# A change to a kernel

A Trainium2 kernel in raw Bass. Each change is traced through the code before it is run; then its result is given, and at the end why.

## The inputs

The reference program's inputs, by name, type and shape:

~~~text
x: float32 [2, 1024, 2048]
ctx_4096: float32 [2, 2048, 2048]
L0_xattn_x1_scale: float32 [1]
L0_xattn_x1_zp: float32 [1]
L0_xattn_x2_scale: float32 [1]
L0_xattn_x2_zp: float32 [1]
L0_ffn_weight_q3: int8 [131072, 12]
L0_ffn_weight_norm: float32 [131072, 1]
L0_ffn_bias: float32 [2048]
~~~

## The kernel

This version passes the check below. Parts that the changes do not touch are left out, as marked.

~~~python
import concourse.bass as bass
from concourse import mybir
from contextlib import ExitStack
P = 128
B, M, D = 2, 1024, 2048
N = 512
NC = D // N
T = D // P
RT = M // P
NT = B * RT
I = 4
G = NT // I
H1 = B * NC * RT // I
GROUP = 32
BYTES = D * 3 // 8
BP = BYTES // P
EPS = 1e-5
RSQRT_SEED = float(0x5F3759DF)
ROUND = 12582912.0
NEWTON = 3
XL = 7 + 3 * NEWTON
COPIES = 32
YL = 7 + 3 * NEWTON
UNITS = T // 2
WPREP = 3
DVE_SUMS = WPREP + 1
def build(nc, x, ctx, s1, z1, s2, z2, wq, wn, bias, out):
    fp32, fp16, i32, i16, u8 = (mybir.dt.float32, mybir.dt.float16, mybir.dt.int32,
                                mybir.dt.int16, mybir.dt.uint8)
    ALU = mybir.AluOpType
    ACT = mybir.ActivationFunctionType
    AX = mybir.AxisListType
    x_rows = x.rearrange("b m n -> (b m) n")
    out_rows = out.rearrange("b m n -> (b m) n")
    x1_rows = nc.dram_tensor("x1_scratch", [NT * P, D], fp32, kind="Internal").ap()
    stack = ExitStack()
    with stack:
        def sb(name, shape, dt):
            return stack.enter_context(nc.sbuf_tensor(name, shape, dt))
        def sem(name):
            return stack.enter_context(nc.semaphore(name))
        W = sb("W", [P, NC, 2, T, N], fp16)
        u2 = W[:, 1]
        def u1T_rows(b, r, half):
            rows_ = W[:, NC - 1 - b].rearrange("p a t n -> p (a t n)")
            if half is None:
                return rows_[:, bass.ds(r * D, D)]
            return rows_[:, bass.ds(r * D + half * (D // 2), D // 2)]
# ... lines 49 to 59 left out
        def y_parts(g, i):
            return full_h if isinstance(g, int) and g == 0 and i % 2 == 1 else rows
        resid = sb("resid", [P, I, N], fp32)
        misc = sb("misc", [P, D], fp32)
# ... lines 64 to 96 left out
        acc = [stack.enter_context(nc.psum_tensor(f"acc{i}", [P, N], fp32)) for i in range(I)]
        tpA = stack.enter_context(nc.psum_tensor("tpA", [P, 2 * N], fp16))
        tpB = stack.enter_context(nc.psum_tensor("tpB", [P, 2 * N], fp16))
        tp = [tpA, tpB]
        psC = stack.enter_context(nc.psum_tensor("psC", [P, N], fp32))
        tpW = stack.enter_context(nc.psum_tensor("tpW", [P, 2 * N], fp16))
# ... lines 103 to 122 left out
        ctx_rounded = sem("ctx_rounded")
        u2_ready = sem("u2_ready")
        col_link = sem("col_link")
        colpart_ready = sem("colpart_ready")
# ... lines 127 to 158 left out
        def tiles_before(h, i):
            return I * h + i + 1
        @block.sync
        def _(sp):
            def load_resid(h, i):
                if h < H1:
                    s, j = h // 2, h % 2
                    n, c = RT * (s // NC) + I * j + i, s % NC
                    src = x_rows[n * P:(n + 1) * P, c * N:(c + 1) * N]
                else:
                    g, c = (h - H1) // NC, (h - H1) % NC
                    src = x1_rows[(I * g + i) * P:(I * g + i + 1) * P, c * N:(c + 1) * N]
                if h > 0:
                    sp.wait_ge(stored[i], 16 * h)
                sp.dma_start(resid[:, i], src).then_inc(resid_loaded[i], 16)
            def load_ahead(h, i):
                if i == 0:
                    load_resid(h, 3)
                elif h + 1 < H1 + G * NC:
                    load_resid(h + 1, i - 1)
            def store_x1(h, i):
                s, j = h // 2, h % 2
                n, c = RT * (s // NC) + I * j + i, s % NC
                sp.wait_ge(tile_done, tiles_before(h, i))
                sp.dma_start(x1_rows[n * P:(n + 1) * P, c * N:(c + 1) * N], resid[:, i]).then_inc(stored[i], 16)
            def load_y0(i):
                if i == 0:
                    sp.wait_ge(acc_ready, RT * NC)
                    for n in range(I):
                        sp.wait_ge(stored[n], 16 * RT)
                sp.dma_start(y0_in[:, i], x1_rows[i * P:(i + 1) * P, :]).then_inc(y0_loaded[i], 16)
            def load_x1(g, i):
                y = g * I + i
                if isinstance(g, int) and g == 1 and i < 2:
                    sp.wait_ge(wl_ready, NC * UNITS)
                else:
                    sp.wait_ge(yl_ready, y - 1)
                sp.dma_start(y_in[i % 2], x1_rows[bass.ds(y * P, P), :]).then_inc(x1_loaded[i % 2], 16)
            def load_weights(c):
                if isinstance(c, int) and c == 0:
                    sp.wait_ge(amax_ready, 1)
                else:
                    sp.wait_ge(code_link, 16 * c)
                sp.dma_start(bytes_in, wq_chunks[:, bass.ds(c * NC, NC), :]).then_inc(bytes_loaded, 16)
                sp.dma_start(norms_in[:, :, :], wn_chunks[:, bass.ds(c * NC, NC), :]).then_inc(norms_loaded, 16)
# ... lines 204 to 215 left out
            def next_x(m):
                sp.wait_ge(x_rounded, m - 3)
                sp.dma_start(x_in[:, m % 4], x_rows[m * P:(m + 1) * P, :]).then_inc(x_loaded[m % 4], 16)
# ... lines 219 to 243 left out
            def step2(g, c, last_c, last_g, weights=False):
# ... lines 245 to 247 left out
                for i in range(I):
# ... lines 249 to 257 left out
                    elif last_c:
                        n, cc, j, hh = g * I + (I + i - 1), 0, i - 1, h + 1
                    else:
                        n, cc, j, hh = g * I + (i - 1), c + 1, i - 1, h + 1
                    if not (last_g and last_c and i > 0):
# ... lines 263 to 272 left out
                load_x1(g + 1, 1)
                with sp.Fori(0, NC - 1) as c:
                    step2(g, c, False, False)
                step2(g, NC - 1, True, False)
            with sp.Fori(0, NC - 1) as c:
                step2(G - 1, c, False, True)
            step2(G - 1, NC - 1, True, True)
            for i in range(I):
                sp.wait_ge(stored[i], 16 * (H1 + G * NC))
        @block.gpsimd
        def _(pool):
            pool.memset(ones_h[:, :], 1.0).then_inc(const_set, 1)
            pool.memset(ident_h[:, :], 0.0).then_inc(ident_clear, 1)
            pool.memset(ident_f[:, :], 0.0).then_inc(ident_clear, 1)
            pool.wait_ge(ident_clear, 2)
            for m in (ident_h, ident_f):
                pool.affine_select(out=m[:, :], in_=m[:, :], compare_op=ALU.not_equal, fill=1.0, base=0,
                                   pattern=[[-1, P]], channel_multiplier=1).then_inc(const_set, 1)
            pool.wait_ge(amax_ready, 1)
            pool.partition_all_reduce(gmax, amax, P, bass.bass_isa.ReduceOp.max).then_inc(gmax_ready, 1)
        @block.scalar
        def _(act):
            def load_ctx(v):
                b, c, q = v // 16, v // 4 % NC, v % 4
                load_ctx_at(2 + v % 2, b * D + q * 4 * P, c * N)
            def load_ctx_at(slot, row, col):
                src = ctx_rows[bass.ds(row, 4 * P), bass.ds(col, N)]
                act.dma_start(ctx_in[:, slot].rearrange("p (t n) -> p t n", t=4),
                              src.rearrange("(t p) n -> p t n", p=P)).then_inc(ctx_loaded[slot], 16)
            def load_x(pair, a):
                slot = 2 * (pair % 2) + a
                act.dma_start(x_in[:, slot], x_rows[(pair * 2 + a) * P:(pair * 2 + a + 1) * P, :]).then_inc(x_loaded[slot], 16)
            def round_ctx(vp, a):
                v = vp * 2 + a
                if isinstance(vp, int) and vp < 2:
                    slot = (v + 2) % 4
                    act.wait_ge(ctx_loaded[slot], 16)
                else:
                    slot = 2 + a
                    act.wait_ge(ctx_loaded[slot], vp * 16)
                if not (isinstance(v, int) and v == 0):
                    act.wait_ge(u2_ready, v)
                act.activation(ctx_q, ctx_in[:, slot], ACT.Relu, bias=par[:, 3:4], scale=inv2).then_inc(ctx_rounded, 1)
            def round_x(pair, a, load):
                m, slot = pair * 2 + a, 2 * (pair % 2) + a
                act.wait_ge(x_loaded[slot], 16 * (pair // 2 + 1))
                act.wait_ge(xstat_link, pair * XL + XL)
                if not (isinstance(m, int) and m == 0):
                    act.wait_ge(u1_ready, m)
                act.activation(x_q, x_in[:, slot], ACT.Relu, bias=small[:, 6, a:a + 1],
                               scale=small[:, 5, a:a + 1]).then_inc(x_rounded, 1)
                if load is not None:
                    act.wait_ge(x_rounded, m + 1)
                    load_x(load, a)
            def transposed_x(pair, slot, b):
                m = pair * 2 + slot
                for a in range(2):
                    act.wait_ge(u1T_done, m * 2 + (a + 1))
                    act.activation(u1T_rows(b, m - RT * b, a), tp[a][:, :], ACT.Copy).then_inc(u1T_ready, 1)
            def shift_rows(s):
                act.wait_ge(colsum_done, s + 1)
                act.activation(shift, psC[0:2 * COPIES, :], ACT.Copy, scale=d1c[0:2 * COPIES]).then_inc(shift_high, 1)
            def weights_prep(c):
                act.wait_ge(normsT_done, c + 1)
                act.wait_ge(bytesT_done, c + 1)
                act.wait_ge(wscale_link, 5)
                act.activation(scaled, psC[:, :], ACT.Copy, scale=wscale).then_inc(scaled_ready, 1)
                for w, (bank, half) in enumerate(((tpB, 0), (tpW, 1))):
                    act.activation(words[:, w].bitcast(fp32), bank[:, half * N:(half + 1) * N], ACT.Copy,
                                   scale=65536.0).then_inc(top_ready, 1)
            def weights_high(n, c, t, src):
                act.wait_ge(wf_ready, n + 1)
                act.activation(W[:, c, 0, bass.ds(t, 2), :], src, ACT.Copy).then_inc(wh_ready, 1)
            def y_high(g, i):
                y = g * I + i
                if isinstance(g, int) and g == 0:
                    src = y0_in[:, i]
                    act.wait_ge(y0_loaded[i], 16)
                else:
                    src = y_in[i % 2]
                    act.wait_ge(x1_loaded[i % 2], g * 32 + (16 * (i // 2) - 16))
                if isinstance(g, int) and g == 0:
                    act.wait_ge(ystat_link, YL)
                else:
                    act.wait_ge(ystat_link, y * YL - 2 * YL)
                if not (isinstance(g, int) and g == 0):
                    act.wait_ge(yT_done, y * 4 - 2)
                    act.wait_ge(yl_ready, y)
                elif y >= 2:
                    act.wait_ge(yT_done, y * 4 - 6)
                    act.wait_ge(yl_ready, y - 1)
                else:
                    act.wait_ge(u1T_done, 2 * NT)
                    act.wait_ge(u2_ready, 4 * B * NC)
                act.activation(y_parts(g, i)[:, 0], src, ACT.Identity, bias=small[:, 6, i:i + 1],
                               scale=small[:, 5, i:i + 1]).then_inc(yh_ready, 1)
            def transposed_y(y, i, part):
                for a in range(2):
                    act.wait_ge(yT_done, y * 4 + (2 * part + a + 1))
                    act.activation(yT[:, i, part, a * T // 2:(a + 1) * T // 2, :].rearrange("p t m -> p (t m)"),
                                   tpy[2 * part + a], ACT.Copy).then_inc(yT_ready, 1)
            ctx_rows = ctx.rearrange("b k n -> (b k) n")
            def ctx_unit(v):
                round_ctx(v // 2, v % 2)
                act.wait_ge(ctx_rounded, v + 1)
                load_ctx(v + 2)
            act.wait_ge(par_loaded, 64)
            act.activation(warm, par[:, 0:1], ACT.Relu)
            act.wait_ge(drv_ready, 1)
            round_ctx(0, 0)
            round_x(0, 0, None)
            round_ctx(0, 1)
            round_x(0, 1, None)
            transposed_x(0, 0, 0)
            transposed_x(0, 1, 0)
            round_x(1, 0, None)
            round_ctx(1, 0)
            round_x(1, 1, None)
            round_ctx(1, 1)
            shift_rows(0)
            transposed_x(1, 0, 0)
            transposed_x(1, 1, 0)
            round_x(2, 0, 4)
            round_x(2, 1, 4)
            ctx_unit(4)
            transposed_x(2, 0, 0)
            transposed_x(2, 1, 0)
            ctx_unit(5)
            round_x(3, 0, 5)
            round_x(3, 1, 5)
            transposed_x(3, 0, 0)
            transposed_x(3, 1, 0)
            ctx_unit(6)
            round_x(4, 0, 6)
            ctx_unit(7)
            round_x(4, 1, 6)
            for s in range(1, B * NC - 1):
                shift_rows(s)
                def step(j):
                    h = j + 2 * s
                    def ctx_step(a):
                        round_ctx(h + 2, a)
                        if isinstance(j, int):
                            if h + 3 >= 2 * B * NC:
                                return
                            now = nxt = (h + 3) // 2
                        else:
                            now, nxt = s + 1, s + 2
                        act.wait_ge(ctx_rounded, h * 2 + (a + 5))
                        row = [b * D + q * 4 * P for b, q in ((now // NC, 2 + a), (nxt // NC, a))]
                        col = [n % NC * N for n in (now, nxt)]
                        load_ctx_at(2 + a, j * (row[1] - row[0]) + row[0] if now != nxt else row[(h + 3) % 2 == 0],
                                    j * (col[1] - col[0]) + col[0])
                    ctx_step(0)
                    if s in (1, 2):
                        transposed_x(h + 2, 0, 1)
                        if h < 5:
                            round_x(h + 3, 0, h + 5 if h < 3 else None)
                        transposed_x(h + 2, 1, 1)
                    ctx_step(1)
                    if s in (1, 2) and h < 5:
                        round_x(h + 3, 1, h + 5 if h < 3 else None)
                    if s == 2 and j == 1:
                        weights_prep(0)
                    if s >= WPREP:
                        n = j + 2 * (s - WPREP)
                        weights_high(n, 0, n * 2, wf)
                if s in (1, 2, B * NC - 2):
                    for j in range(2):
                        step(j)
                else:
                    with act.Fori(0, 2) as j:
                        step(j)
            shift_rows(B * NC - 1)
            y_high(0, 0)
            act.wait_ge(shift_ready, B * NC)
            act.wait_ge(ctx_rounded, 4 * B * NC)
            y_high(0, 1)
            for i in range(I):
                transposed_y(i, i, 0)
                if i < I - 2:
                    y_high(0, i + 2)
                transposed_y(i, i, 1)
            def next_group(g):
                y_high(g + 1, 0)
                for i in range(I):
                    act.wait_ge(acc_ready, g * (I * NC) + (I * (H1 + NC - 1) + i + 1))
                    transposed_y(g * I + (I + i), i, 0)
                    if i < I - 1:
                        y_high(g + 1, i + 1)
                    transposed_y(g * I + (I + i), i, 1)
            def chunk_high(c):
                with act.Fori(0, UNITS // 2) as w:
                    for a in range(2):
                        weights_high(w * 2 + (c * UNITS + a), c, w * 4 + 2 * a, wf2[:, a])
            weights_prep(1)
            act.wait_ge(acc_ready, I * H1)
            chunk_high(1)
            with act.Fori(2, NC) as c:
                weights_prep(c)
                chunk_high(c)
            next_group(0)
            with act.Fori(1, G - 1) as g:
                next_group(g)
        @block.vector
        def _(dve):
            TS, TT, STT = nc.vector.tensor_scalar, nc.vector.tensor_tensor, nc.vector.scalar_tensor_tensor
            def rsqrt(cols, signal, base):
                v, y, t = small[:, 0, cols], small[:, 1, cols], small[:, 2, cols]
                TS(y.bitcast(i32), v.bitcast(i32), -0.5, RSQRT_SEED, ALU.mult, ALU.add).then_inc(signal, 1)
                for k in range(NEWTON):
                    dve.wait_ge(signal, base + (3 * k + 1))
                    TT(t, y, y, ALU.mult).then_inc(signal, 1)
                    dve.wait_ge(signal, base + (3 * k + 2))
                    STT(t, t, -0.5, v, ALU.mult, ALU.mult).then_inc(signal, 1)
                    dve.wait_ge(signal, base + (3 * k + 3))
                    STT(y, t, 1.5, y, ALU.add, ALU.mult).then_inc(signal, 1)
                dve.wait_ge(signal, base + (3 * NEWTON + 1))
            def x_partial(pair, a):
                slot = 2 * (pair % 2) + a
                dve.wait_ge(x_loaded[slot], 16 * (pair // 2 + 1))
                for c in range(NC):
                    last = nc.vector.bn_stats(bn_x[:, a, c, :], x_in[:, slot, c * N:(c + 1) * N])
                if a == 1:
                    last.then_inc(xstat_link, 1)
            def x_scale(pair):
                base = pair * XL
                if not (isinstance(pair, int) and pair == 0):
                    dve.wait_ge(x_rounded, pair * 2)
                dve.wait_ge(xstat_link, base + 1)
                nc.vector.memset(small[:, 4, :], EPS)
                for a in range(2):
                    last = nc.vector.bn_aggr(mv_x[:, a, :], bn_x[:, a].rearrange("p c k -> p (c k)"))
                last.then_inc(xstat_link, 1)
                dve.wait_ge(xstat_link, base + 2)
                TT(small[:, 0, 0:2], mv_x[:, :, 1], small[:, 4, 0:2], ALU.add).then_inc(xstat_link, 1)
                dve.wait_ge(xstat_link, base + 3)
                rsqrt(slice(0, 2), xstat_link, base + 3)
                TS(small[:, 5, 0:2], small[:, 1, 0:2], inv1, None, ALU.mult).then_inc(xstat_link, 1)
                dve.wait_ge(xstat_link, base + (5 + 3 * NEWTON))
                TT(small[:, 3, 0:2], mv_x[:, :, 0], small[:, 5, 0:2], ALU.mult).then_inc(xstat_link, 1)
                dve.wait_ge(xstat_link, base + (6 + 3 * NEWTON))
                TS(small[:, 6, 0:2], small[:, 3, 0:2], -1.0, par[:, 1:2], ALU.mult, ALU.add).then_inc(xstat_link, 1)
            def take_x(pair, slot):
                m = pair * 2 + slot
                dve.wait_ge(x_rounded, m + 1)
                if not (isinstance(m, int) and m < 2):
                    dve.wait_ge(u1T_done, m * 2 - 2)
                TS(rows[:, slot], x_q, 255.0, c1, ALU.min, ALU.subtract).then_inc(u1_ready, 1)
            def take_ctx(vp, slot, s, q):
                dve.wait_ge(ctx_rounded, vp * 2 + (slot + 1))
                if s >= 2:
                    dve.wait_ge(acc_ready, RT * (s - 1))
                TS(u2[:, s % 2, bass.ds(q * 4, 4), :], ctx_q.rearrange("p (t n) -> p t n", t=4),
                   255.0, c2, ALU.min, ALU.subtract).then_inc(u2_ready, 1)
            def sum_ctx(s, j):
                n = j + 2 * (s - DVE_SUMS)
                dve.wait_ge(u2_ready, s * 4 + (j * 2 + 2))
                if not (isinstance(n, int) and n == 0):
                    dve.wait_ge(colpart_ready, n)
                TT(coltmp, u2[:, s % 2, bass.ds(j * 8, 4), :], u2[:, s % 2, bass.ds(j * 8 + 4, 4), :],
                   ALU.add).then_inc(col_link, 1)
                dve.wait_ge(col_link, n * 2 + 1)
                TT(coltmp[:, 0:2], coltmp[:, 0:2], coltmp[:, 2:4], ALU.add).then_inc(col_link, 1)
                dve.wait_ge(col_link, n * 2 + 2)
                if s > DVE_SUMS:
                    dve.wait_ge(colsum_done, s)
                TT(colpart[:, j, :], coltmp[:, 0], coltmp[:, 1], ALU.add).then_inc(colpart_ready, 1)
            def shift_low(s):
                low = slice(COPIES, 2 * COPIES)
                dve.wait_ge(shift_high, s + 1)
                STT(shift[low], psC[low, :], d1c[low], shift[low], ALU.mult, ALU.subtract).then_inc(shift_ready, 1)
            def row_sums(b):
                dve.wait_ge(rowsum_done, RT * (b + 1))
                nc.vector.tensor_copy(rowsum[:, RT * b:RT * (b + 1)], sums[:, RT * b:RT * (b + 1)]).then_inc(rowsum_ready, 1)
            def finish_x1(h, i):
                dve.wait_ge(resid_loaded[i], h * 16 + 16)
                dve.wait_ge(acc_ready, h * I + (i + 1))
                STT(resid[:, i], acc[i][:, :], s12, resid[:, i], ALU.mult, ALU.add).then_inc(tile_done, 1)
            def y_partial(src, i, last_one):
                for c in range(NC):
                    last = nc.vector.bn_stats(bn_1[:, i, c, :], src[:, c * N:(c + 1) * N])
                if last_one:
                    last.then_inc(ystat_link, 1)
            def y_scale(tiles, base):
                cols = slice(tiles[0], tiles[-1] + 1)
                dve.wait_ge(ystat_link, base + 1)
                nc.vector.memset(small[:, 4, :], EPS)
                for i in tiles:
                    last = nc.vector.bn_aggr(mv_1[:, i, :], bn_1[:, i].rearrange("p c k -> p (c k)"))
                last.then_inc(ystat_link, 1)
                dve.wait_ge(ystat_link, base + 2)
                TT(small[:, 0, cols], mv_1[:, cols, 1], small[:, 4, cols], ALU.add).then_inc(ystat_link, 1)
                dve.wait_ge(ystat_link, base + 3)
                rsqrt(cols, ystat_link, base + 3)
                TT(small[:, 3, cols], mv_1[:, cols, 0], small[:, 1, cols], ALU.mult).then_inc(ystat_link, 1)
                nc.vector.tensor_copy(small[:, 5, cols], small[:, 1, cols]).then_inc(ystat_link, 1)
                dve.wait_ge(ystat_link, base + (6 + 3 * NEWTON))
                TS(small[:, 6, cols], small[:, 3, cols], -1.0, None, ALU.mult).then_inc(ystat_link, 1)
            def y_stats(g, i):
                dve.wait_ge(x1_loaded[i % 2], g * 32 + (16 * (i // 2) - 16))
                y_partial(y_in[i % 2], i, True)
                y_scale((i,), g * (I * YL) + (i - 3) * YL)
            def take_y(g, i):
                y = g * I + i
                dve.wait_ge(yh_ready, y + 1)
                src = y0_in[:, i] if isinstance(g, int) and g == 0 else y_in[i % 2]
                TS(src, src, small[:, 5, i:i + 1], small[:, 6, i:i + 1], ALU.mult, ALU.add).then_inc(y_ready, 1)
                dve.wait_ge(y_ready, y + 1)
                if not (isinstance(g, int) and g == 0):
                    dve.wait_ge(yT_done, y * 4)
                elif y >= 2:
                    dve.wait_ge(yT_done, y * 4 - 4)
                parts = y_parts(g, i)
                TT(parts[:, 1], src, parts[:, 0], ALU.subtract).then_inc(yl_ready, 1)
            def weights_in(c):
                dve.wait_ge(norms_loaded, c * 16 + 16)
                if not (isinstance(c, int) and c == 0):
                    dve.wait_ge(normsT_done, c)
                nc.vector.tensor_copy(
                    norms_2[:, :, :].rearrange("p o (k two) -> p (o k) two", two=2),
                    norms_in[:, :, :].rearrange("p o k -> p (o k)").unsqueeze(2).to_broadcast(
                        [P, NC * D // GROUP, 2])).then_inc(norms2_ready, 1)
                dve.wait_ge(bytes_loaded, c * 16 + 16)
                if not (isinstance(c, int) and c == 0):
                    dve.wait_ge(wl_ready, c * UNITS)
                nc.vector.tensor_copy(bytes_h, bytes_in).then_inc(bytesh_ready, 1)
            def weights_words(c):
                for w, (mid, low) in enumerate(((tpA[:, N:2 * N], tpA[:, 0:N]), (tpW[:, 0:N], tpB[:, N:2 * N]))):
                    dve.wait_ge(top_ready, c * 2 + 2)
                    wordf = words[:, w].bitcast(fp32)
                    STT(wordf, mid, 256.0, wordf, ALU.mult, ALU.add).then_inc(word_link, 1)
                    dve.wait_ge(word_link, c * 4 + (2 * w + 1))
                    STT(words[:, w], low, 1.0, wordf, ALU.mult, ALU.add).then_inc(word_link, 1)
            def weights_unit(n, c, word):
                dve.wait_ge(word_link, c * 4 + 4)
                if not (isinstance(n, int) and n == 0):
                    dve.wait_ge(wl_ready, n)
                    dve.wait_ge(code_link, n * 2)
                TS(codes[:, 0], words[:, word], 7, None, ALU.bitwise_and)
                TS(codes[:, 1], words[:, word], 3, 7, ALU.logical_shift_right, ALU.bitwise_and).then_inc(code_link, 1)
                dve.wait_ge(code_link, n * 2 + 1)
                TS(words[:, word], words[:, word], 6, None, ALU.logical_shift_right).then_inc(code_link, 1)
                dve.wait_ge(scaled_ready, c + 1)
                STT(wf, codes, -3.5, scaled.unsqueeze(1).to_broadcast([P, 2, N]), ALU.add, ALU.mult).then_inc(wf_ready, 1)
            def weights_low(n, c, t, src):
                dve.wait_ge(wh_ready, n + 1)
                TT(W[:, c, 1, bass.ds(t, 2), :], src, W[:, c, 0, bass.ds(t, 2), :], ALU.subtract).then_inc(wl_ready, 1)
# ... lines 621 to 634 left out
            def link(ins):
                links[0] += 1
                ins.then_inc(drv_link, 1)
                dve.wait_ge(drv_link, links[0])
            dve.wait_ge(par_loaded, 64)
            nc.vector.reciprocal(inv1, par[:, 0:1])
            nc.vector.reciprocal(inv2, par[:, 2:3])
            link(TT(s12, par[:, 0:1], par[:, 2:3], ALU.mult))
            for c_, z_ in ((c1, par[:, 1:2]), (c2, par[:, 3:4])):
                link(TS(c_, z_, 0.0, 255.0, ALU.max, ALU.min))
                link(TS(c_, c_, ROUND, None, ALU.add))
                link(TS(c_, c_, ROUND, None, ALU.subtract))
            TT(d2, c2, par[:, 3:4], ALU.subtract)
            link(TT(d1, c1, par[:, 1:2], ALU.subtract))
            TS(kd1, d1, float(D), None, ALU.mult)
            TT(s12d2, s12, d2, ALU.mult)
            TS(d1c, d1, 1.0 / COPIES, None, ALU.mult).then_inc(drv_ready, 1)
            dve.wait_ge(drv_ready, 1)
            x_partial(0, 0)
            x_partial(0, 1)
            x_scale(0)
            take_ctx(0, 0, 0, 0)
            take_x(0, 0)
            x_partial(1, 0)
            take_ctx(0, 1, 0, 1)
            take_x(0, 1)
            x_partial(1, 1)
            x_scale(1)
            take_x(1, 0)
            take_ctx(1, 0, 0, 2)
            x_partial(2, 0)
            take_x(1, 1)
            take_ctx(1, 1, 0, 3)
            x_partial(2, 1)
            x_scale(2)
            for s in range(B * NC):
                b, c = s // NC, s % NC
                shift_low(s)
                if s == WPREP:
                    weights_words(0)
                if s == NC + 1:
                    row_sums(1)
                def step(j):
                    h = j + 2 * s
                    def tile(i):
                        finish_x1(h, i)
                    n = j + 2 * (s - WPREP)
                    if s == 0 and j == 0:
                        tile(0)
                        take_x(2, 0)
                        tile(1)
                        x_partial(3, 0)
                        take_x(2, 1)
                        x_partial(3, 1)
                        take_ctx(2, 0, 1, 0)
                        x_scale(3)
                        take_ctx(2, 1, 1, 1)
                        tile(2)
                        take_x(3, 0)
                        x_partial(4, 0)
                        tile(3)
                        take_x(3, 1)
                        x_partial(4, 1)
                        x_scale(4)
                    elif s == 0:
                        tile(0)
                        take_ctx(3, 0, 1, 2)
                        tile(1)
                        take_x(4, 0)
                        take_ctx(3, 1, 1, 3)
                        tile(2)
                        x_partial(5, 0)
                        take_x(4, 1)
                        x_partial(5, 1)
                        tile(3)
                        x_scale(5)
                    elif s in (1, 2):
                        tile(0)
                        take_ctx(h + 2, 0, s + 1, j * 2)
                        if h == 5:
                            weights_in(0)
                        if h < 4:
                            x_partial(h + 4, 0)
                        tile(1)
                        if h < 5:
                            take_x(h + 3, 0)
                        take_ctx(h + 2, 1, s + 1, j * 2 + 1)
                        if h < 4:
                            x_partial(h + 4, 1)
                        tile(2)
                        if h < 5:
                            take_x(h + 3, 1)
                        tile(3)
                        if h < 4:
                            x_scale(h + 4)
                    elif s < B * NC - 1:
                        tile(0)
                        take_ctx(h + 2, 0, s + 1, j * 2)
                        if s > NC:
                            i = h - 2 * (NC + 1)
                            dve.wait_ge(y0_loaded[i], 16)
                            y_partial(y0_in[:, i], i, i == I - 1)
                        tile(1)
                        take_ctx(h + 2, 1, s + 1, j * 2 + 1)
                        sum_ctx(s + 1, j)
                        tile(2)
                        weights_unit(n, 0, (s - WPREP) // 2)
                        tile(3)
                        weights_low(n, 0, n * 2, wf)
                        if s == B * NC - 2 and j == 1:
                            y_scale(range(I), 0)
                    else:
                        for i in range(I):
                            tile(i)
                            if (j, i) in ((0, 0), (0, 2), (1, 0), (1, 1)):
                                take_y(0, 2 * j + (i + 1) // 2)
                            if (j, i) == (1, 2):
                                weights_in(1)
                if s < WPREP or s > NC:
                    for j in range(2):
                        step(j)
                else:
                    with dve.Fori(0, 2) as j:
                        step(j)
                if s == 0:
                    row_sums(0)
                    dve.wait_ge(normsall_loaded, 16)
                    nc.vector.tensor_reduce(out=amax, in_=norms_all, axis=AX.X, op=ALU.max,
                                            apply_absolute_value=True).then_inc(amax_ready, 1)
                if s == 1:
                    dve.wait_ge(gmax_ready, 1)
                    TS(wexp, gmax, 2.0 ** -100, 2.0 ** 100, ALU.max, ALU.min).then_inc(wscale_link, 1)
                    dve.wait_ge(wscale_link, 1)
                    TS(wexp.bitcast(i32), wexp.bitcast(i32), 0x7F800000, None, ALU.bitwise_and).then_inc(wscale_link, 1)
                    dve.wait_ge(wscale_link, 2)
                    nc.vector.reciprocal(wscale, wexp).then_inc(wscale_link, 1)
                    dve.wait_ge(wscale_link, 3)
                    TS(wscale, wscale, 2.0 / 7.0, None, ALU.mult).then_inc(wscale_link, 2)
            dve.wait_ge(rowsum_ready, B)
            TS(rowadd[:, :], rowsum[:, :], kd1, s12d2, ALU.add, ALU.mult).then_inc(rowadd_link, 1)
            dve.wait_ge(rowadd_link, 1)
            dve.wait_ge(bias_loaded, 16)
            def residual(h, i, n, c):
                dve.wait_ge(resid_loaded[i], h * 16 + 16)
                STT(resid[:, i], resid[:, i], rowadd[:, bass.ds(n, 1)], misc[:, bass.ds(c * N, N)],
                    ALU.add, ALU.add).then_inc(resid_ready, 1)
            def finish_out(h, i):
                dve.wait_ge(resid_ready, (h - H1) * I + (i + 1))
                dve.wait_ge(acc_ready, h * I + (i + 1))
                STT(resid[:, i], acc[i][:, :], wexp, resid[:, i], ALU.mult, ALU.add).then_inc(tile_done, 1)
            def step2(g, c):
                h = g * NC + c + H1
                for i in range(I):
                    residual(h, i, g * I + i, c)
                    finish_out(h, i)
            def last_step2(g):
                h = g * NC + (H1 + NC - 1)
                y_stats(g + 1, 2)
                for i in range(I):
                    residual(h, i, g * I + i, NC - 1)
                    finish_out(h, i)
                    if i < I - 1:
                        take_y(g + 1, i + 1)
                    if i == 1:
                        y_stats(g + 1, 3)
            def chunk_step(c):
                h = c + H1
                weights_words(c + 1)
                for u in range(UNITS):
                    weights_unit2(c, u)
                    if u > 0:
                        weights_low(c * UNITS + (UNITS + u - 1), c + 1, 2 * (u - 1), wf2[:, (u - 1) % 2])
                    if u in (2, 4, 7):
                        i = (2, 4, 7).index(u)
                        residual(h, i, i, c)
                        finish_out(h, i)
                weights_low(c * UNITS + (2 * UNITS - 1), c + 1, 2 * (UNITS - 1), wf2[:, 1])
                residual(h, I - 1, I - 1, c)
            with dve.Fori(0, NC - 2) as c:
                chunk_step(c)
                weights_in(c + 2)
                finish_out(c + H1, I - 1)
            chunk_step(NC - 2)
            y_stats(1, 0)
            finish_out(NC - 2 + H1, I - 1)
            take_y(1, 0)
            y_stats(1, 1)
            last_step2(0)
            with dve.Fori(1, G - 1) as g:
                y_stats(g + 1, 0)
                take_y(g + 1, 0)
                y_stats(g + 1, 1)
                with dve.Fori(0, NC - 1) as c:
                    step2(g, c)
                last_step2(g)
            with dve.Fori(0, NC) as c:
                step2(G - 1, c)
        @block.tensor
        def _(pe):
            def transpose_x(pair, slot):
                m = pair * 2 + slot
                pe.wait_ge(u1_ready, m + 1)
                for a in range(2):
                    if not (isinstance(m, int) and m == 0):
                        pe.wait_ge(u1T_ready, m * 2 + (a - 1))
                    for t in range(T // 2):
                        k = a * T // 2 + t
                        last = nc.tensor.transpose(tp[a][:, t * P:(t + 1) * P],
                                                   rows[:, slot, k * P:(k + 1) * P], ident_h[:, :])
                    last.then_inc(u1T_done, 1)
            def transpose_y(g, i):
                y = g * I + i
                for part, ready in enumerate((yh_ready, yl_ready)):
                    pe.wait_ge(ready, y + 1)
                    for a in range(2):
                        if not (isinstance(y, int) and y == 0):
                            pe.wait_ge(yT_ready, y * 4 + (2 * part + a - 3))
                        for t in range(T // 2):
                            k = a * T // 2 + t
                            last = nc.tensor.transpose(tpy[2 * part + a][:, t * P:(t + 1) * P],
                                                       y_parts(g, i)[:, part, k:D:T], ident_h[:, :])
                        last.then_inc(yT_done, 1)
            def transpose_weights(c):
                pe.wait_ge(norms2_ready, c + 1)
                for o in range(NC):
                    last = nc.tensor.transpose(psC[:, o * P:(o + 1) * P], norms_2[:, o, :], ident_f[:, :])
                last.then_inc(normsT_done, 1)
                pe.wait_ge(bytesh_ready, c + 1)
                for k in range(BP):
                    bank, half = ((tpA, 0), (tpA, 1), (tpB, 0), (tpB, 1), (tpW, 0), (tpW, 1))[k]
                    for o in range(NC):
                        last = nc.tensor.transpose(bank[:, half * N + o * P:half * N + (o + 1) * P],
                                                   bytes_h[:, o, k:BYTES:BP], ident_h[:, :])
                last.then_inc(bytesT_done, 1)
            y_turns = ((0, 1), (0, 3), (1, 1), (1, 2))
            def sum_slices(s, q0, q1):
                if s > 0:
                    pe.wait_ge(shift_ready, s)
                if s == WPREP:
                    pe.wait_ge(scaled_ready, 1)
                for t in range(4 * q0, 4 * q1):
                    last = nc.tensor.matmul(psC[:, :], ones_h[:, :], u2[:, s % 2, t, :], start=(t == 0), stop=(t == T - 1))
                if q1 == 4:
                    last.then_inc(colsum_done, 1)
            def sum_columns(s):
                pe.wait_ge(colpart_ready, 2 * (s - DVE_SUMS + 1))
                pe.wait_ge(shift_ready, s)
                for j in range(2):
                    last = nc.tensor.matmul(psC[:, :], ones_h[:, :], colpart[:, j, :], start=(j == 0), stop=(j == 1))
                last.then_inc(colsum_done, 1)
            def slices1(i, s, r, ts):
                for t in ts:
                    nc.tensor.matmul(acc[i][:, :], u1T_rows(s // NC, r, None)[:, t * P:(t + 1) * P],
                                     u2[:, s % 2, t, :], start=(t == 0), stop=False)
            def finish1(i, s, r):
                pe.wait_ge(shift_ready, s + 1)
                nc.tensor.matmul(acc[i][:, :], ones_h[0:2 * COPIES, :], shift, start=False, stop=True).then_inc(acc_ready, 1)
                if s % NC == 0:
                    b = s // NC
                    for t in range(T):
                        last = nc.tensor.matmul(sums[:, bass.ds(RT * b + r, 1)], u1T_rows(b, r, None)[:, t * P:(t + 1) * P],
                                                ones_h[:, 0:1], start=(t == 0), stop=(t == T - 1))
                    last.then_inc(rowsum_done, 1)
            def product1(h, i, s, j):
                b = s // NC
                if s % NC == 0:
                    pe.wait_ge(u1T_ready, (j * I + (RT * b + i + 1)) * 2)
                if not (isinstance(h, int) and h == 0):
                    pe.wait_ge(tile_done, h * I + (i + 1 - I))
                slices1(i, s, j * I + i, range(T))
                if i > 0:
                    if i == 1:
                        finish1(0, s, j * I)
                    finish1(i, s, j * I + i)
            def product2(h, i, y, c, first):
                if first:
                    pe.wait_ge(yT_ready, y * 4 + 4)
                pe.wait_ge(tile_done, h * I + (i + 1 - I))
                for t in range(T):
                    yh, yl = yT[:, i, 0, t, :], yT[:, i, 1, t, :]
                    wh, wl = W[:, c, 0, t, :], W[:, c, 1, t, :]
                    nc.tensor.matmul(acc[i][:, :], yh, wh, start=(t == 0), stop=False)
                    nc.tensor.matmul(acc[i][:, :], yh, wl, start=False, stop=False)
                    last = nc.tensor.matmul(acc[i][:, :], yl, wh, start=False, stop=(t == T - 1))
                last.then_inc(acc_ready, 1)
            pe.wait_ge(const_set, 3)
            for a in range(2):
                transpose_x(0, a)
            for q in range(4):
                pe.wait_ge(u2_ready, q + 1)
                sum_slices(0, q, q + 1)
                for i in range(2):
                    if q == 0:
                        pe.wait_ge(u1T_ready, 2 * i + 2)
                    slices1(i, 0, i, range(4 * q, 4 * q + 4))
            for a in range(2):
                transpose_x(1, a)
            for i in range(2):
                finish1(i, 0, i)
            for i in range(2):
                product1(0, 2 + i, 0, 0)
                transpose_x(2, i)
            for i in range(I):
                product1(1, i, 0, 1)
                if i < 2:
                    transpose_x(3, i)
            for s in range(1, B * NC):
                pe.wait_ge(u2_ready, 4 * (s + 1))
                if s < DVE_SUMS:
                    sum_slices(s, 0, 4)
                else:
                    sum_columns(s)
                if s == NC:
                    pe.wait_ge(word_link, 4)
                def step(j):
                    h = j + 2 * s
                    for i in range(I):
                        if s == WPREP - 1 and j == 1 and i == I - 1:
                            pe.wait_ge(shift_ready, WPREP)
                            pe.wait_ge(u1T_ready, 2 * NT)
                            pe.wait_ge(rowsum_ready, 1)
                            transpose_weights(0)
                        product1(h, i, s, j)
                        if s in (1, 2) and i < 2:
                            transpose_x(h + 2, i)
                        if s == B * NC - 1 and (j, i) in y_turns:
                            if i == 1 and j == 0:
                                pe.wait_ge(rowsum_ready, B)
                                pe.wait_ge(shift_ready, B * NC)
                            transpose_y(0, y_turns.index((j, i)))
                if s in (1, 2, B * NC - 1):
                    for j in range(2):
                        step(j)
                else:
                    with pe.Fori(0, 2) as j:
                        step(j)
            def step2(g, c, first=False):
                for i in range(I):
                    product2(g * NC + c + H1, i, g * I + i, c, first)
            def last_step2(g):
                for i in range(I):
                    product2(g * NC + (H1 + NC - 1), i, g * I + i, NC - 1, False)
                    transpose_y(g + 1, i)
            def chunk_products(c):
                pe.wait_ge(wl_ready, c * UNITS + UNITS)
                for i in range(I):
                    product2(c + H1, i, i, c, True)
            pe.wait_ge(yT_ready, 4 * I)
            transpose_weights(1)
            chunk_products(0)
            with pe.Fori(1, NC - 1) as c:
                pe.wait_ge(word_link, c * 4 + 4)
                transpose_weights(c + 1)
                chunk_products(c)
            pe.wait_ge(wl_ready, NC * UNITS)
            pe.wait_ge(word_link, NC * 4)
            last_step2(0)
            with pe.Fori(1, G - 1) as g:
                step2(g, 0, True)
                with pe.Fori(1, NC - 1) as c:
                    step2(g, c)
                last_step2(g)
            step2(G - 1, 0, True)
            with pe.Fori(1, NC) as c:
                step2(G - 1, c)
_INS = ['x', 'ctx_4096', 'L0_xattn_x1_scale', 'L0_xattn_x1_zp', 'L0_xattn_x2_scale', 'L0_xattn_x2_zp',
        'L0_ffn_weight_q3', 'L0_ffn_weight_norm', 'L0_ffn_bias']
def kernel(**inputs):
    import numpy as _np
    import concourse.bacc as _bacc
    from concourse import mybir as _mybir
    from concourse.bass_utils import run_bass_kernel_spmd as _run
    nc = _bacc.Bacc("TRN2", target_bir_lowering=False, num_devices=1)
    arrays, args = {}, []
    for name in _INS:
        a = _np.ascontiguousarray(inputs[name])
        if a.dtype.itemsize == 1:
            a = a.view(_np.int32)
        arrays[f"in_{name}"] = a
        args.append(nc.dram_tensor(f"in_{name}", a.shape, _mybir.dt.from_np(a.dtype), kind="ExternalInput").ap())
    args.append(nc.dram_tensor("out_0", (B, M, D), _mybir.dt.float32, kind="ExternalOutput").ap())
    build(nc, *args)
    r = _run(nc, [arrays], core_ids=[0])
    return r.results[0]["out_0"]
~~~

## The check

Each version is built for the chip and then run in the instruction-level simulator with its race detector on. The run must end, and the outputs must be finite and agree with the reference within bounds. A version can fail by a data race, a semaphore race, a deadlock, NaN or inf, wrong values, a read of memory that it has not written, or a refusal by the build. The simulator fills memory that was never written with NaN and refuses most reads of bytes that still belong to an earlier tile.

## Change 1, to the kernel above

~~~diff
--- before.py
+++ after.py
@@ -429,6 +429,8 @@
                         if h < 5:
                             round_x(h + 3, 0, h + 5 if h < 3 else None)
                         transposed_x(h + 2, 1, 1)
+                    if s == B * NC - 2 and j == 1:
+                        y_high(0, 0)
                     ctx_step(1)
                     if s in (1, 2) and h < 5:
                         round_x(h + 3, 1, h + 5 if h < 3 else None)
@@ -444,7 +446,6 @@
                     with act.Fori(0, 2) as j:
                         step(j)
             shift_rows(B * NC - 1)
-            y_high(0, 0)
             act.wait_ge(shift_ready, B * NC)
             act.wait_ge(ctx_rounded, 4 * B * NC)
             y_high(0, 1)
@@ -730,25 +731,27 @@
                     elif s < B * NC - 1:
                         tile(0)
                         take_ctx(h + 2, 0, s + 1, j * 2)
-                        if s > NC:
-                            i = h - 2 * (NC + 1)
+                        y_tiles = {2 * NC + 2: (0,), 2 * NC + 3: (1,), 2 * NC + 4: (2, 3)}.get(h, ()) if s > NC else ()
+                        for i in y_tiles:
                             dve.wait_ge(y0_loaded[i], 16)
                             y_partial(y0_in[:, i], i, i == I - 1)
                         tile(1)
                         take_ctx(h + 2, 1, s + 1, j * 2 + 1)
                         sum_ctx(s + 1, j)
+                        if s == B * NC - 2 and j == 1:
+                            take_y(0, 0)
                         tile(2)
                         weights_unit(n, 0, (s - WPREP) // 2)
                         tile(3)
                         weights_low(n, 0, n * 2, wf)
-                        if s == B * NC - 2 and j == 1:
+                        if s == B * NC - 2 and j == 0:
                             y_scale(range(I), 0)
                     else:
                         for i in range(I):
                             tile(i)
-                            if (j, i) in ((0, 0), (0, 2), (1, 0), (1, 1)):
-                                take_y(0, 2 * j + (i + 1) // 2)
-                            if (j, i) == (1, 2):
+                            if (j, i) in ((0, 0), (0, 2), (1, 0)):
+                                take_y(0, 2 * j + i // 2 + 1)
+                            if (j, i) == (1, 1):
                                 weights_in(1)
                 if s < WPREP or s > NC:
                     for j in range(2):
@@ -866,7 +869,7 @@
                         last = nc.tensor.transpose(bank[:, half * N + o * P:half * N + (o + 1) * P],
                                                    bytes_h[:, o, k:BYTES:BP], ident_h[:, :])
                 last.then_inc(bytesT_done, 1)
-            y_turns = ((0, 1), (0, 3), (1, 1), (1, 2))
+            y_turns = ((0, 0), (0, 2), (1, 0), (1, 2))
             def sum_slices(s, q0, q1):
                 if s > 0:
                     pe.wait_ge(shift_ready, s)
@@ -958,7 +961,7 @@
                         if s in (1, 2) and i < 2:
                             transpose_x(h + 2, i)
                         if s == B * NC - 1 and (j, i) in y_turns:
-                            if i == 1 and j == 0:
+                            if i == 0 and j == 0:
                                 pe.wait_ge(rowsum_ready, B)
                                 pe.wait_ge(shift_ready, B * NC)
                             transpose_y(0, y_turns.index((j, i)))
~~~

### Trace

1. The diff, hunk by hunk.
   - ACT `step(j)`: `y_high(0, 0)` is inserted at s = 6, j = 1, between `ctx_step(0)` and `ctx_step(1)`. It touches y0_in[:, 0], `small`, `rows`, `yh_ready`, and waits on `y0_loaded`, `ystat_link`, `u1T_done`, `u2_ready`.
   - ACT after `shift_rows(B * NC - 1)`: the old `y_high(0, 0)` is removed.
   - DVE, s in 3..6: the statistics of y0_in are scheduled by `y_tiles` (bn_1, `y0_loaded`, `ystat_link`). `take_y(0, 0)` is added at s = 6, j = 1 after `sum_ctx`, and `y_scale` moves from j = 1 to j = 0.
   - DVE, s = 7: the turns of `take_y` become (0,0), (0,2), (1,0), and `weights_in(1)` moves to (1,1).
   - PE: `y_turns` becomes (0,0), (0,2), (1,0), (1,2), and the rowsum/shift waits move to (0,0). The banks are tpy.

2. Constants: NC = 4, B*NC = 8, RT = 8, NT = 16, I = 4, H1 = 16, YL = 16, NEWTON = 3.
   At s = 6 the half-steps are h = 12 and h = 13. ACT unrolls s in (1, 2, 6), so j is a Python int there and the `j == 1` test is legal. DVE unrolls s > 4, so h is an int where `.get(h, ())` is evaluated. For s = 3 and 4 the conditional takes `()` without evaluating the lookup. The build has nothing to refuse here.

3. Do the statistics still cover all four tiles, once each? The keys are 10: (0,), 11: (1,), 12: (2, 3), and h = 13 gives none. `y_partial(..., i == I - 1)` increments `ystat_link` once, at i = 3, h = 12. `y_scale(range(I), 0)` follows at h = 12.
   Its increments are bn_aggr 1 (to 2), the add (3), rsqrt 1 + 9 = 10 (13), the product (14), the copy (15) and the final TS (16). So `ystat_link` reaches YL = 16 at the end of h = 12, ahead of the new `y_high`, which waits for 16. The statistics wait is satisfiable if the y0 loads have been issued. Where SP calls `load_y0` lies in lines left out, so nothing is claimed about that position.

4. What does the moved `y_high(0, 0)` wait for? With g = 0 and i = 0, y = 0. The waits are:
   - `act.wait_ge(y0_loaded[i], 16)`
   - `act.wait_ge(ystat_link, YL)`, that is 16
   - in the last branch, as y is below 2: `act.wait_ge(u1T_done, 2 * NT)`, that is 32, and `act.wait_ge(u2_ready, 4 * B * NC)`, that is 32.
   
   The `u1T_done` count: `transpose_x` runs for 16 tiles with two increments each, the last in s = 2, h = 5. It is 32 well before s = 6. That one is met.

5. Can `u2_ready` be 32 at that place? The printed increment is the one in `take_ctx`.
   - Prologue: (0,0), (0,1), (1,0), (1,1) give 4.
   - s = 0: vp 2 and 3, two slots each, give 8.
   - s = 1 to 5: vp = h + 2, four calls per s, give 12, 16, 20, 24, 28.
   - s = 6: h = 12 has vp = 14 for 29 and 30; h = 13 has vp = 15 for 31 and 32.
   
   The total is 32, which agrees with PE's `pe.wait_ge(u2_ready, 4 * (s + 1))` at s = 7. The 32nd increment is therefore that of `take_ctx(15, 1, 7, 3)` and no earlier one.

6. What does `take_ctx(15, 1, ...)` need? Its first wait is `dve.wait_ge(ctx_rounded, vp * 2 + (slot + 1))` = 32.
   `ctx_rounded` is incremented by `round_ctx` once per call. The prologue has four direct calls and `ctx_unit(4)` to `ctx_unit(7)`, giving 8. Steps s = 1 to 5 add four each, giving 28. At s = 6, j = 0 adds two, giving 30. At j = 1, `ctx_step(0)` calls `round_ctx(15, 0)`, giving 31, and `ctx_step(1)` calls `round_ctx(15, 1)`, giving 32.
   So the value 32 comes only from the call that now stands behind `y_high(0, 0)` on the same engine.

7. Could `ctx_step(0)` supply more, or could ACT pass the wait? `ctx_step(0)` has one activation. After it, h + 3 = 16 >= 16 makes it return before any load, so it adds nothing more. A wait in ACT's stream blocks what follows: the Trainium skill's PSUM page calls ScalarE's queue strict FIFO, and the sequencer program itself reads `wait_ge` before the later instructions. `round_ctx(15, 1)` is therefore not reached.

8. The cycle written out with values:
   - ACT: `ctx_rounded` = 31, stopped in `y_high(0, 0)` on `u2_ready` >= 32.
   - DVE: `take_ctx(15, 0)` has raised `u2_ready` to 31. After tile(1) it stops in `take_ctx(15, 1)` on `ctx_rounded` >= 32. That call stands before `sum_ctx`, `take_y(0, 0)` and tile(2).
   
   Neither can move. PE runs out soon after: product h = 14 needs s = 7 and `u2_ready` >= 32. SP ends waiting for `tile_done`. In the old order `y_high(0, 0)` followed all of s = 6 and `shift_rows(7)`, so `ctx_rounded` was 32 by then and the wait was met.

9. Remaining places, briefly. `take_y(0, 0)` on DVE waits `yh_ready` >= 1, which only the blocked `y_high` would give; being behind `take_ctx(15, 1)`, it is never reached. At s = 7 the remaining turns map to `2 * j + i // 2 + 1`: (0,0) is 1, (0,2) is 2, (1,0) is 3, so each tile is taken once. PE's turns index 0 to 3 once each. `weights_in(1)` needs `norms_loaded` 32 and `normsT_done` 1, neither tied to the move.

10. Does anything fail earlier? Up to h = 13 the new accesses are the reads of y0_in[:, 2] and y0_in[:, 3] at h = 12, each behind its `y0_loaded[i]` wait, and the writes of `small` by `y_scale`. The x-phase's last reader of `small` on ACT is `round_x(7, 1)` in s = 2, and `take_ctx` in later steps waits for later ACT work, so that reader is long finished. The early write to `rows` never executes. No earlier race appears in the printed lines.

11. Weighing: the cycle of steps 5 to 8 is independent of timing, since both counts are exact totals and each last increment sits behind the other's wait. Were `load_y0` placed late on SP, the result would again be a stop. The forecast is that the run halts at s = 6, j = 1 with ACT waiting for `u2_ready` 32 and DVE waiting for `ctx_rounded` 32.

Verdict before the run: it deadlocks (chance of passing: 2 in 100).

### Result

The version deadlocked.

~~~text
DeadlockException: Deadlock detected!
simulate(): machine quiescent with 6 timeline(s) still parked — deadlock:
  Core 0: ACT waits for DVE, DVE waits for ACT.
  The program has branches, so an instruction said to be still to come may never run.
  Core 0: ACT is stuck at I-1292 (Activation, kernel.py:367): u2_ready (Sem135) is 31 and must be >= 32. DVE I-2703 (TensorScalarPtr, kernel.py:527) would add 1, but comes 1 instruction after I-2702, where DVE is stuck.
  Core 0: DVE is stuck at I-2702 (EventSemaphore, just before kernel.py:527): ctx_rounded (Sem134) is 31 and must be >= 32. ACT I-1295 (Activation, kernel.py:315) would add 1, but comes 2 instructions after I-1292, where ACT is stuck.
  Core 0: PL is stuck at I-9967 (EventSemaphore, just after kernel.py:292): barrier_Pool_Activation_PE_DVE_SP_gather (Sem96) is 0 and must be >= 4. ACT I-9958 (Drain) would add 1, but comes 154 instructions after I-1292, where ACT is stuck; 3 more instructions would add to it.
  Core 0: SP is stuck at I-308 (DMACopy, kernel.py:183): tile_done (Sem150) is 54 and must be >= 55. DVE I-2718 (TensorScalarPtr, kernel.py:552) would add 1, but comes 10 instructions after I-2702, where DVE is stuck; 33 more instructions would add to it.
  Core 0: PE is stuck at I-6960 (EventSemaphore, just before kernel.py:886): u2_ready (Sem135) is 31 and must be >= 32. DVE I-2703 (TensorScalarPtr, kernel.py:527) would add 1, but comes 1 instruction after I-2702, where DVE is stuck.
~~~

## Trying a fix

Steps 6 and 8 name this fault: ACT at line 367 holds `u2_ready` at 31, DVE before 527 holds `ctx_rounded` at 31. `y_high(0, 0)` must follow `ctx_step(1)`, yet precede `weights_high`, whose `wf_ready` comes after `take_y(0, 0)` on DVE.

~~~diff
--- before.py
+++ after.py
@@ -430,7 +430,7 @@
                             round_x(h + 3, 0, h + 5 if h < 3 else None)
                         transposed_x(h + 2, 1, 1)
+                    ctx_step(1)
                     if s == B * NC - 2 and j == 1:
                         y_high(0, 0)
-                    ctx_step(1)
                     if s in (1, 2) and h < 5:
                         round_x(h + 3, 1, h + 5 if h < 3 else None)
~~~

`round_ctx(15, 1)` now raises `ctx_rounded` to 32, so `take_ctx(15, 1)` can raise `u2_ready` to 32 and release `y_high(0, 0)`. Then `take_y(0, 0)` and `weights_unit` run before `weights_high` needs `wf_ready`. The s = 7 turns count out without a cycle. The risk is in left-out lines: `rows` may share bytes with a buffer still in use, or SP may load weights too late for the earlier `weights_in(1)`. Passing is likely. Chance of passing: 82 in 100.

The patched version passed the check.

The run confirms that the patch's order breaks the cycle; the patched version was not run on a chip. The engines only wait on the counts that the forecast says they hold: ACT's stop keeps `ctx_rounded` at 31, and DVE's stop keeps `u2_ready` at 31. The patch cures the fault without an added wait. It gives up starting `y_high(0, 0)` before `round_ctx(15, 1)`, but still puts it ahead of `weights_high` and `shift_rows(7)`. "must follow" holds as long as the `u2_ready` wait stands for i = 0. The forecast's two risks were guesses at left-out lines.

## Why change 1 failed

An engine stopped at a wait cannot reach a later increment in its own stream; this follows from the code. In the passing kernel `y_high(0, 0)` stood after all of s = 6 and `shift_rows(B * NC - 1)`, so every `round_ctx` was already issued. The Trainium skill's page on hangs names unsatisfiable semaphore waits as a cause, so a chip would hang too (not run).

The trace in hindsight. The forecast of the trace was right, and steps 5 to 8 decided it.

Step 10 is false in "the new accesses are the reads of y0_in[:, 2] and y0_in[:, 3] at h = 12". The old `i = h - 2 * (NC + 1)` already read tile 2 at h = 12, so only tile 3 moved, from 13 to 12.

Step 9 lists two waits for `weights_in(1)`; the code also has `bytes_loaded` 32 and `wl_ready` 8. Its "neither tied to the move" is false for `norms_loaded` 32: `load_weights(1)` waits for `code_link` 16, whose last increment is in `weights_unit` at s = 6, j = 1, which the change put behind `take_y(0, 0)` and so behind the moved `y_high(0, 0)`.

Step 3 left the placement of `load_y0` open. The first result settles it as far as needed: ACT had passed `y0_loaded` and `ystat_link` and stood at `u2_ready`. The patched version then passed with the statistics, the `take_y` turns and the earlier `weights_in(1)` as the change placed them.

To carry over. When a helper is moved earlier in an engine's stream, take each wait inside it, find the exact increment that reaches its count, and follow that increment's own waits, and the waits before it in its engine's stream, back to see whether one needs an instruction the move has just put behind the helper.
